# A change to a kernel

A Trainium2 kernel in raw Bass. Each change is traced through the code before it is run; then its result is given, and at the end why.

## The inputs

The reference program's inputs, by name, type and shape:

~~~text
L0_attn_X: float32 [8, 1024, 128]
L0_attn_W_Q: float32 [128, 128]
L0_attn_W_K: float32 [128, 128]
L0_attn_W_V: float32 [128, 128]
L0_ffn_router_w: float32 [128, 8]
L0_ffn_router_b: float32 [8]
L0_ffn_we_gate: float32 [8, 128, 128]
L0_ffn_we_up: float32 [8, 128, 128]
L0_ffn_we_down: float32 [8, 128, 128]
L1_attn_W_Q: float32 [128, 1024]
L1_attn_W_K: float32 [128, 1024]
L1_attn_W_V: float32 [128, 1024]
L1_attn_gn_weight: float32 [128]
L1_attn_gn_bias: float32 [128]
L1_ffn_Wg: float32 [128, 32]
L1_ffn_W1: float32 [32, 128, 64]
L1_ffn_W2: float32 [32, 64, 128]
L1_ffn_W3: float32 [32, 128, 64]
L1_ffn_Ws1: float32 [128, 128]
L1_ffn_Ws2: float32 [128, 128]
L1_ffn_Ws3: float32 [128, 128]
~~~

## The kernel

This version passes the check below. Parts that the changes do not touch are left out, as marked.

~~~python
import numpy as np
import concourse.bass as bass
from concourse import mybir
from contextlib import ExitStack
F32 = mybir.dt.float32
BF16 = mybir.dt.bfloat16
U32 = mybir.dt.uint32
I32 = mybir.dt.int32
ALU = mybir.AluOpType
ACT = mybir.ActivationFunctionType
AX = mybir.AxisListType
P = 128
B, T, D = 8, 1024, 128
NT = T // P
HALF = NT // 2
BANK = 512
EPS = 1e-5
E0, F0, K0 = 8, 128, 2
E1, F1, K1 = 32, 64, 4
CAP = 4 * (B * T * K1) // E1
H = 8
GAMMA = 0.96875
ROPE = 64
GROUPS = 16
GW = D // GROUPS
GRP = 4
# ... lines 27 to 29 left out
YK = 16
XE, YE = 3, 3
HB = BANK // D
def constants():
# ... lines 34 to 40 stand in the diff
    grow = GAMMA ** (np.arange(T, dtype=np.float64))
    return {
        "c_ident": np.eye(P, dtype=np.float32),
        "c_cos": tiles(cos),
# ... lines 45 to 50 left out
        "c_iota": np.tile(np.arange(E1, dtype=np.float32), (P, 1)),
    }
def two_layer_block(nc, a, out):
    ctx = ExitStack()
    with ctx:
        def sb(name, shape, dt=F32):
            return ctx.enter_context(nc.sbuf_tensor(name, shape, dt))
        signals = []
        def signal(name):
            signals.append(ctx.enter_context(nc.semaphore(name)))
            return signals[-1]
        class Chain:
            def __init__(self, signal, eng):
                self.sem, self.eng, self.n = signal, eng, 0
            def link(self, ins):
                self.n += 1
# ... lines 67 to 73 stand in the diff
        ones_h = sb("ones_h", [P, P], BF16)
        decay = sb("decay", [P, NT])
        undecay = sb("undecay", [P, NT])
        iota = sb("iota", [P, E1])
# ... lines 78 to 94 left out
        yk = sb("yk", [P, YK, D])
# ... lines 96 to 102 left out
        lg = sb("lg", [P, NT, E1])
        top = sb("top", [P, NT, 8])
# ... lines 105 to 112 stand in the diff
        esum = sb("esum", [P, NT])
        rsum = sb("rsum", [P, NT])
        wk = [sb(f"wk{i}", [P, NT, K1]) for i in range(3)]
        running = sb("running", [P, E1])
        ranks_sb = sb("ranks_sb", [P, NT * E1 + E1])
# ... lines 118 to 123 left out
        ones = sb("ones", [P, E1])
# ... lines 125 to 129 left out
        ecol = sb("ecol", [P, 1])
        etab = [sb(f"etab{i}", [1, n], I32) for i, n in enumerate((TILES0, TILES1))]
        rQT = qT = sb("qT", [P, T])
        rKT = kT = sb("kT", [P, T])
        v0 = sb("v0", [P, NT, D])
        pr = [sb(f"pr{i}", [P, T]) for i in range(2)]
        pT = [sb(f"pT{i}", [P, T]) for i in range(2)]
        nmx = sb("nmx", [P, NT])
        den = sb("den", [P, NT])
        rden = sb("rden", [P, NT])
# ... lines 140 to 158 stand in the diff
        psum = ctx.enter_context(nc.psum_tensor("psum", [P, 8 * BANK], F32))
        bank = [psum[:, i * BANK:(i + 1) * BANK] for i in range(8)]
# ... lines 161 to 167 left out
        e_back = [[ctx.enter_context(nc.semaphore(f"e_back{i}_{j}")) for j in range(NT)] for i in range(2)]
        dve_done = signal("dve_done")
# ... lines 170 to 183 left out
        r_read = [signal(f"r_read{i}") for i in range(2)]
        r_col = [signal(f"r_col{i}") for i in range(2)]
        r_row = [signal(f"r_row{i}") for i in range(2)]
        r_tab = [signal(f"r_tab{i}") for i in range(2)]
# ... lines 188 to 203 left out
        m_gu = signal("m_gu")
        m_sg = signal("m_sg")
        m_hm = signal("m_hm")
# ... lines 207 to 210 left out
        m_sum = [signal(f"m_sum{i}") for i in range(2)]
        m_g = [signal(f"m_g{i}") for i in range(2)]
        z_gu = signal("z_gu")
        z_s = signal("z_s")
        z_h = signal("z_h")
        z_d = signal("z_d")
        z_y = signal("z_y")
# ... lines 218 to 223 stand in the diff
        t_tT = signal("t_tT")
        t_q = signal("t_q")
        t_a = signal("t_a")
        t_am = signal("t_am")
        t_g = signal("t_g")
        t_gs = signal("t_gs")
        t_o = signal("t_o")
# ... lines 231 to 237 stand in the diff
        rows_in = [nc.dram_tensor(f"rows_in{i}", (n * P, D), F32, kind="Internal").ap() for i, n in enumerate(n_tiles)]
        rows_out = [nc.dram_tensor(f"rows_out{i}", (n * P, D), F32, kind="Internal").ap() for i, n in enumerate(n_tiles)]
        rows_zero = ctx.enter_context(nc.semaphore("rows_zero"))
        n_zero = sum(n_tiles) // NT
        groups_of = lambda *layers: [(layer, i) for layer in layers for i in range(n_tiles[layer] // GRP)]
        y_store = out.rearrange("b (t p) d -> p (b t) d", p=P)
        x_load = a["L0_attn_X"].rearrange("b (t p) d -> p (b t) d", p=P)
        gu, dn, wr, experts = [gu0, gu1], [dn0, dn1], [wr0, wr1], [E0, E1]
# ... lines 246 to 254 stand in the diff
            eng.sem_inc(counted, 1)
        def turns(eng, turn):
            turn(0, 0, False, True)
            with eng.Fori(0, B // 2 - 1) as pair:
                turn(pair * 2 + 1, 1, True, True)
# ... lines 260 to 265 stand in the diff
        def _(sp):
            loads = [
                (ident[:], a["c_ident"]), (cos[:], a["c_cos"]), (sin[:], a["c_sin"]), (causal[:], a["c_causal"]),
                (before, a["c_before"]), (decay[:], a["c_decay"]), (undecay[:], a["c_undecay"]),
# ... lines 270 to 285 left out
            for dst, src in loads:
                sp.dma_start(dst, src).then_inc(s_w, 16)
# ... lines 288 to 290 left out
            for rows, n in zip(rows_in, n_tiles):
                for k in range(n // NT):
                    sp.dma_start(rows[k * T:(k + 1) * T, :].rearrange("(p r) d -> p (r d)", p=P),
                                 acc[:].rearrange("p t d -> p (t d)")).then_inc(rows_zero, 16)
# ... lines 295 to 321 left out
        def _(pool):
            nc.gpsimd.memset(ones_h[:], 1.0).then_inc(s_const, 1)
            nc.gpsimd.memset(eps[:], EPS).then_inc(s_const, 1)
            nc.gpsimd.memset(running[:], 0.0).then_inc(s_const, 1)
            nc.gpsimd.memset(acc[:], 0.0).then_inc(s_const, 1)
            nc.gpsimd.memset(ones[:], 1.0).then_inc(s_const, 1)
            pool.wait_ge(s_w, 16 * n_loads)
            pool.wait_ge(rows_zero, 16 * n_zero)
            def send(layer, par, n):
                at = slots[layer * (1 + par)]
                nc.gpsimd.indirect_dma_start(rows_in[layer], bass.IndirectOffsetOnAxis(ap=at[:, n:n + 1], axis=0),
                                             xn[layer][:, n % NT, :], None).then_inc(e_sent[layer], 16)
# ... lines 334 to 336 left out
            def fetch(layer, par, t):
                at, ring = slots[layer * (1 + par)], YK // chosen[layer]
                if t >= ring:
                    pool.wait_ge(m_sum[layer], t - ring + 1)
                for k in range(chosen[layer]):
                    n = k * NT + t
                    nc.gpsimd.indirect_dma_start(yk[:, t % ring * chosen[layer] + k, :], None, rows_out[layer],
                                                 bass.IndirectOffsetOnAxis(ap=at[:, n:n + 1], axis=0)
                                                 ).then_inc(e_back[layer][t], 16)
            def turn(b, par, prev, more):
                pool.wait_ge(r_slot[0], 1)
                for n in range(K0 * NT):
                    send(0, 0, n)
                answers_stored(len(groups_of(0)))
                for t in range(NT):
                    fetch(0, 0, t)
# ... lines 353 to 373 stand in the diff
                assert numbers == list(range(numbers[0], numbers[-1] + 1))
# ... lines 375 to 381 left out
        def _(act):
# ... lines 383 to 385 left out
            def transposed(layer):
                for h in range(2):
                    act.wait_ge(xT_ps[layer], h + 1)
                    nc.scalar.copy(xT[:, h * BANK:(h + 1) * BANK], bank[h]).then_inc(xT_sb[layer], 1)
# ... lines 390 to 394 left out
            def mixture(work, between):
                for i in range(len(work) + 3):
                    if i < len(work):
# ... lines 398 to 400 left out
                        nc.scalar.copy(xeT[:, i % 2, :], bank[0]).then_inc(m_xT, 1)
                    if 1 <= i <= len(work):
                        k = i - 1
# ... lines 404 to 410 stand in the diff
                        k = i - 3
                        layer, g = work[k]
# ... lines 413 to 415 left out
                        nc.scalar.copy(ye[k % YE][:].rearrange("p t d -> p (t d)"), bank[4 + k % 2]).then_inc(m_y, 1)
# ... lines 417 to 420 left out
            def mixture_silu(layer, h):
                act.wait_ge(m_sum[layer], (h + 1) * HALF)
                half = acc[:, h * HALF:(h + 1) * HALF, :]
                nc.scalar.activation(half, half, ACT.Silu).then_inc(m_g[layer], 1)
            def shared(par):
                for h in range(2):
# ... lines 427 to 433 stand in the diff
                                   bank[6 + h]).then_inc(z_y, 1)
# ... lines 435 to 437 left out
            def silu_v(i):
                for h in range(2):
                    act.wait_ge(t_proj, 6 * i + 5 + h)
# ... lines 441 to 446 stand in the diff
                    act.wait_ge(t_g, 2 * (i - 1))
                nc.scalar.activation(rQ[i % 2][:], rp[:, 0, :], ACT.Silu).then_inc(t_q, 1)
# ... lines 449 to 451 left out
            def turn(b, par, prev, more):
                transposed(0)
                for j in range(4):
                    act.wait_ge(a_proj, j + 1)
                    dst, h = (qT, kT)[j // 2], j % 2
                    nc.scalar.activation(dst[:, h * BANK:(h + 1) * BANK], bank[2 + j], ACT.Copy,
                                         scale=float(D) ** -0.5 if j < 2 else 1.0).then_inc(a_qk, 1)
                if prev:
                    group_norm()
                for q in range(NT):
# ... lines 462 to 470 left out
                    nc.scalar.copy(pT[q % 2][:, BANK:], bank[5]).then_inc(a_pTa, 1)
# ... lines 472 to 480 left out
                else:
                    mixture(groups_of(0), lambda i: None)
                    mixture_silu(0, 0)
                    mixture_silu(0, 1)
# ... lines 485 to 490 stand in the diff
                    for j in range(4):
                        act.wait_ge(t_t, 4 * i + j + 1)
# ... lines 493 to 504 stand in the diff
            turns(act, turn)
            group_norm()
            mixture(groups_of(1), lambda i: None)
            mixture_silu(1, 0)
            mixture_silu(1, 1)
        @block.vector
        def _(dve):
            chain = Chain(dve_done, dve)
            link = chain.link
            tt = nc.vector.tensor_tensor
            dve.wait_ge(s_w, 16 * n_loads)
            nc.vector.tensor_copy(before_h[:], before).then_inc(s_const, 1)
# ... lines 517 to 524 left out
            def ln_norm(n, src):
                dve.wait_ge(ln_std[n], 1)
                link(nc.vector.reciprocal(rstd[:], std[:]))
                for t in range(NT):
                    nc.vector.tensor_scalar(xn[n % 2][:, t, :], src[:, t, :], mv[:, t, 0:1], rstd[:, t:t + 1],
                                            ALU.subtract, ALU.mult).then_inc(ln_xn[n], 1)
            def router_logits(layer, b):
                n = experts[layer]
                dve.wait_ge(r_lg[layer], 1)
                ps = bank[7][:, 0:NT * n].rearrange("p (t e) -> p t e", e=n)
# ... lines 535 to 540 left out
            def router_choose(layer, b):
                n, k = experts[layer], chosen[layer]
                for t in range(NT):
                    ins = nc.vector.max(top[:, t, :], lg[:, t, 0:n])
                link(ins)
                largest = top[:, :, 0:1]
# ... lines 547 to 556 stand in the diff
                m = NT * n
                if k == 2:
                    tt(mask_h[:, 0:m], hot[:, 0, 0:m], hot[:, 1, 0:m], ALU.add).then_inc(r_mask[layer], 1)
                else:
                    link(tt(pick[:, 0:2, 0:m], hot[:, 0:2, 0:m], hot[:, 2:4, 0:m], ALU.add))
                    tt(mask_h[:, 0:m], pick[:, 0, 0:m], pick[:, 1, 0:m], ALU.add).then_inc(r_mask[layer], 1)
            def router_slots(layer, par):
# ... lines 564 to 570 stand in the diff
                link(nc.vector.tensor_single_scalar(tiles_i[:, 0:n], tot_i[:, 0:n], 7, ALU.logical_shift_right))
                link(nc.vector.tensor_copy(ntile[:, 0:n], tiles_i[:, 0:n]))
                link(nc.vector.tensor_tensor_scan(endt[:, 0:n], ones[:, 0:n], ntile[:, 0:n], 0.0, ALU.mult, ALU.add))
                link(nc.vector.tensor_scalar(below[:, 0:n], endt[:, 0:n], part[:, 0:1], None, ALU.is_le))
# ... lines 575 to 580 stand in the diff
                last = nc.vector.scalar_tensor_tensor(wide(val), tiled(base), float(P), rank, ALU.mult, ALU.add)
                if layer == 1:
                    link(tt(wide(seen), rank, tiled(running), ALU.add))
                    link(nc.vector.tensor_scalar(seen[:], seen[:], float(CAP), DROP, ALU.is_ge, ALU.mult))
# ... lines 585 to 590 stand in the diff
                if layer == 1:
                    link(nc.vector.tensor_scalar(over[:], slot[:], DROP, None, ALU.is_ge))
                    nc.vector.scalar_tensor_tensor(slots[1 + par][:], over[:], -DROP, slot[:], ALU.mult, ALU.add).then_inc(r_slot[1], 1)
                else:
                    nc.vector.tensor_copy(slots[0][:, 0:k * NT], slot[:, 0:k * NT]).then_inc(r_slot[0], 1)
            def router_weights(layer, par):
                n, k = experts[layer], chosen[layer]
                dve.wait_ge(r_ex[layer], 1)
                among = ex[:, :, E1:E1 + k] if layer == 0 else ex[:, :, 0:n]
                link(nc.vector.tensor_reduce(esum[:], among, AX.X, ALU.add))
                link(nc.vector.reciprocal(rsum[:], esum[:]))
                w = wk[layer * (1 + par)][:, :, 0:k]
                link(tt(w, ex[:, :, E1:E1 + k], rsum[:].unsqueeze(2).to_broadcast([P, NT, k]), ALU.mult))
                if layer == 1:
                    dve.wait_ge(r_slot[1], 1)
                    link(nc.vector.tensor_scalar(over[:], over[:], -1.0, 1.0, ALU.mult, ALU.add))
# ... lines 607 to 613 stand in the diff
                    if i < len(work):
# ... lines 615 to 621 stand in the diff
                        k = i - 1
                        f = W[work[k][0]]
                        dve.wait_ge(m_t, k + 1)
                        if k >= 2:
                            dve.wait_ge(m_d, k - 1)
# ... lines 627 to 648 stand in the diff
                dve.wait_ge(m_g[layer], h + 1)
                link(tt(half(acc), half(acc), half(s[par]), ALU.mult))
                tt(half(dst[par]), half(acc), half(x[par]), ALU.add).then_inc(ready, 1)
                dve.wait_ge(ready, h + 1)
# ... lines 653 to 660 stand in the diff
                link(tt(grp(gdev), r3, one(gsum), ALU.subtract))
# ... lines 662 to 668 stand in the diff
                link(tt(ret[par][:], gdev.rearrange("p (t d) -> p t d", d=D), every(gnw), ALU.mult))
                link(tt(ret[par][:], ret[par][:], every(gnb), ALU.add))
            grp = lambda v: v.rearrange("p (g w) -> p g w", w=GW)
            one = lambda v: v[:].unsqueeze(2).to_broadcast([P, NT * GROUPS, GW])
# ... lines 673 to 707 stand in the diff
                dve.wait_ge(t_o, i + 1)
                nc.vector.tensor_scalar(ret[par][:, c, :], bank[7][:, 0:D], undecay[:, c:c + 1], None, ALU.mult).then_inc(t_od, 1)
            dve.wait_ge(x_first, 16)
            ln_stats(2, x[0])
# ... lines 712 to 718 stand in the diff
                    nc.vector.tensor_copy(v0[:, h * HALF:(h + 1) * HALF, :].rearrange("p t d -> p (t d)"), bank[h]).then_inc(a_v, 1)
                for q in range(NT + 2):
# ... lines 721 to 724 left out
                    if 1 <= q <= NT:
# ... lines 726 to 729 left out
                        nc.vector.tensor_copy(pT[r % 2][:, 0:BANK], bank[4]).then_inc(a_pTd, 1)
                        dve.wait_ge(a_p, r + 1)
                        link(nc.vector.reciprocal(rden[:, r:r + 1], den[:, r:r + 1]))
                    if q >= 2:
                        r = q - 2
                        dve.wait_ge(a_o, r + 1)
# ... lines 736 to 748 stand in the diff
                    def between(i):
                        if i in SUM0:
                            sum_tiles(0, 0, SUM0.index(i), back0)
# ... lines 752 to 770 left out
                for i in range(NT):
                    for j in range(4):
                        if i + 1 < NT:
                            rope(i + 1, j)
                        if j < 2:
# ... lines 776 to 793 stand in the diff
                    ln_norm(0, x[1 - par])
# ... lines 795 to 802 stand in the diff
                end_block(1, (B - 1) % 2, h)
        @block.tensor
        def _(pe):
            mm, transpose = nc.tensor.matmul, nc.tensor.transpose
            pe.wait_ge(s_w, 16 * n_loads)
            pe.wait_ge(s_const, 6)
            def columns(z, n, w=P):
                return z[:, n * w:(n + 1) * w]
            def transposed(layer, ln=None):
                for h in range(2):
                    for t in range(HALF):
                        if ln is not None:
                            pe.wait_ge(ln, h * HALF + t + 1)
# ... lines 816 to 818 left out
            def router(layer, b):
                n = experts[layer]
                for t in range(NT):
                    ins = mm(columns(bank[7], t, n), columns(xT, t), wr[layer][:], start=True, stop=True)
                ins.then_inc(r_lg[layer], 1)
            def ranks(layer, b):
# ... lines 825 to 841 stand in the diff
                    layer, g = work[i]
                    _, expert[i] = nc.values_load_multi_w_load_instructions(
                        etab[layer][0:1, g * GRP:(g + 1) * GRP], engines=[mybir.EngineType.PE], min_val=0,
                        max_val=(experts[layer] - 1) * D,
                        skip_runtime_bounds_check_because="router_slots keeps every tile's expert within the experts")
                def rows(i):
# ... lines 848 to 850 left out
                    for t in range(GRP):
                        ins = transpose(columns(bank[0], t), xe[i % XE][:, t, :], ident[:])
                    ins.then_inc(m_x, 1)
# ... lines 854 to 864 stand in the diff
                        ins = mm(columns(ps, t, 2 * f), columns(xeT[:, i % 2, :], t), weights[:, bass.ds(at, 2 * f)],
                                 start=True, stop=True)
                    ins.then_inc(m_gu, 1)
                def hidden(i):
                    f = W[work[i][0]]
                    pe.wait_ge(m_hm, i + 1)
# ... lines 871 to 886 left out
                read_experts(0)
# ... lines 888 to 897 stand in the diff
                        read_experts(i + 1)
            def shared():
                for h in range(2):
                    mm(bank[2 + 2 * h], gus[:, 0, :], columns(xT, h, BANK), start=True, stop=True)
                    mm(bank[3 + 2 * h], gus[:, 1, :], columns(xT, h, BANK), start=True, stop=True).then_inc(z_gu, 1)
                pe.wait_ge(r_ev[1], 1)
                for h in range(2):
                    pe.wait_ge(z_h, h + 1)
# ... lines 906 to 908 left out
            def turn(b, par, prev, more):
                transposed(0, None if prev else ln_xn[2])
                router(0, b)
                for j in range(4):
                    mm(bank[2 + j], wqkv0[:, j // 2, :], columns(xT, j % 2, BANK), start=True, stop=True).then_inc(a_proj, 1)
# ... lines 914 to 954 left out
                pe.wait_ge(r_tab[0], 1)
# ... lines 956 to 959 left out
                def project(i, j):
                    n = 6 * i + j
                    if n >= 2:
                        before_j = (j - 2) % 6
                        bi = i if j >= 2 else i - 1
# ... lines 965 to 971 stand in the diff
                    q_or_k, h = j % 2, j // 2
                    pe.wait_ge(t_rope, 4 * i + 2 * q_or_k + h + 1)
                    if 4 * i + j >= 2:
                        pe.wait_ge(t_tT, 4 * i + j - 1)
                    for k in range(HB):
                        ins = transpose(columns(bank[2 + q_or_k], k), columns(rp[:, q_or_k, :], h * HB + k), ident[:])
# ... lines 978 to 1007 stand in the diff
                    for m in range(H):
                        mm(bank[7][:, 0:D], columns(rKT, m), columns(rS[i % 2], m), start=m == 0, stop=False)
                def within(i):
# ... lines 1011 to 1017 stand in the diff
                pe.wait_ge(z_y, 2)
                for j in range(4):
                    transpose_half(0, j)
                for i in range(NT):
# ... lines 1022 to 1025 left out
                    for j in range(6):
# ... lines 1027 to 1041 stand in the diff
_INS = ['L0_attn_X', 'L0_attn_W_Q', 'L0_attn_W_K', 'L0_attn_W_V', 'L0_ffn_router_w', 'L0_ffn_router_b',
# ... lines 1043 to 1056 left out
~~~

## The check

Each version is built for the chip and then run in the instruction-level simulator with its race detector on. The run must end, and the outputs must be finite and agree with the reference within bounds. A version can fail by a data race, a semaphore race, a deadlock, NaN or inf, wrong values, a read of memory that it has not written, or a refusal by the build. The simulator fills memory that was never written with NaN and refuses most reads of bytes that still belong to an earlier tile.

## Change 1, to the kernel above

~~~diff
--- before.py
+++ after.py
@@ -34,7 +34,7 @@
     pos = np.arange(T, dtype=np.float32)
     inv = (1.0 / 10000.0 ** (np.arange(0, ROPE, 2, dtype=np.float32) / ROPE)).astype(np.float32)
     ang = np.repeat(pos[:, None] * inv[None, :], 2, axis=-1).astype(np.float64)
-    cos = np.concatenate([np.cos(ang), np.ones((T, D - ROPE))], axis=1)
+    cos = np.cos(ang)
     sin = np.sin(ang) * np.where(np.arange(ROPE) % 2 == 0, -1.0, 1.0)
     tiles = lambda a: np.ascontiguousarray(a.reshape(NT, P, -1).transpose(1, 0, 2).astype(np.float32))
     p = np.arange(P)
@@ -67,7 +67,7 @@
                 ins.then_inc(self.sem, 1)
                 self.eng.wait_ge(self.sem, self.n)
         ident = sb("ident", [P, P])
-        cos = sb("cos", [P, NT, D])
+        cos = sb("cos", [P, NT, ROPE])
         sin = sb("sin", [P, NT, ROPE])
         causal = sb("causal", [P, P])
         before_h = sb("before_h", [P, P], BF16)
@@ -105,8 +105,8 @@
         tix = sb("tix", [P, NT, 8], U32)
         tif = sb("tif", [P, NT, 8])
         hot = sb("hot", [P, K1, NT * E1])
+        pick = sb("pick", [P, K1, NT * E1])
         acc = sb("acc", [P, NT, D])
-        pick = acc[:].rearrange("p (k t) d -> p k (t d)", k=K1)
         mask_h = sb("mask_h", [P, NT * E1], BF16)
         le = sb("le", [P, NT, E1 + K1])
         ex = sb("ex", [P, NT, E1 + K1])
@@ -140,19 +140,18 @@
         xe = [sb(f"xe{i}", [P, GRP, D]) for i in range(XE)]
         xeT, sg, hm, hT = [sb(name, [P, 2, GRP * P]) for name in ("xeT", "sg", "hm", "hT")]
         ye = [sb(f"ye{i}", [P, GRP, D]) for i in range(YE)]
-        zs = sb("zs", [P, BANK])
-        zT = [sb(f"zT{i}", [P, BANK]) for i in range(2)]
+        zs = sg[:, 0, :]
+        zT = [hm[:, i, :] for i in range(2)]
         rp = sb("rp", [P, 2, H * D])
         rsn = sb("rsn", [P, HB, ROPE])
         rQ = pr
         rV = pT
-        rVs = [sb(f"rVs{i}", [P, H * D]) for i in range(2)]
         rA = v0[:].rearrange("p t d -> p (t d)")
         before = sg[:, 0, 0:P]
         rS = [v[:].rearrange("p t d -> p (t d)") for v in (sg, hm)]
         gsum = sb("gsum", [P, NT * GROUPS])
-        gdev = rVs[0][:]
-        gsq = rVs[1][:]
+        g_beside = [v[:].rearrange("p t d -> p (t d)") for v in (sg, hm)]
+        g_behind = [rQT[:], rKT[:]]
         gvar = sb("gvar", [P, NT * GROUPS])
         gstd = sb("gstd", [P, NT * GROUPS])
         grs = sb("grs", [P, NT * GROUPS])
@@ -218,6 +217,7 @@
         x1_ready = signal("x1_ready")
         t_proj = signal("t_proj")
         t_rope = signal("t_rope")
+        t_raw = signal("t_raw")
         t_v = signal("t_v")
         t_vs = signal("t_vs")
         t_t = signal("t_t")
@@ -231,7 +231,7 @@
         t_od = signal("t_od")
         g_var = signal("g_var")
         g_std = signal("g_std")
-        ranks_ps = [bank[7], bank[6]]
+        ranks_ps = bank[7]
         n_loads = 29
         n_tiles = [TILES0, TILES1]
         chosen = [K0, K1]
@@ -246,9 +246,11 @@
         W = [F0, F1]
         CHUNK = lambda i: NT - 1 - i
         def gate_up_ps(work, n):
-            layer, f = work[n][0], W[work[n][0]]
-            ps = psum[:, BANK:3 * BANK] if layer == 0 else bank[1 + n % 2]
-            return ps.rearrange("p (t u f) -> p t u f", u=2, f=f), f
+            layer = work[n][0]
+            f = W[layer]
+            first = 1 + n % 2 if layer else (1, 6)[n % 2]
+            ps = psum[:, first * BANK:(first + GRP * 2 * f // BANK) * BANK]
+            return ps, ps.rearrange("p (t u f) -> p t u f", u=2, f=f)
         def end_turn(eng, b):
             eng.drain().then_inc(turn_over, 1)
             eng.wait_ge(turn_next, b + 1)
@@ -260,6 +262,7 @@
                 turn(pair * 2 + 2, 0, True, True)
             turn(B - 1, 1, True, False)
         SUM0, SILU0, END0 = (12, 14), (14, 16), (15, 17)
+        SUM1, SILU1, END1 = ((1, 0), (3, 1)), (2, 4), ((2, 3), (4, 3))
         STATS1, ROOT1, NORM1 = 17, 19, 20
         block = ctx.enter_context(nc.Block())
         @block.sync
@@ -353,21 +356,23 @@
                 if prev:
                     pool.wait_ge(x1_ready, 2)
                     answers_stored(len(groups_of(0, 1)))
+                    for t in range(3):
+                        fetch(1, 1 - par, t)
                 for i in range(NT):
                     pool.wait_ge(t_v, 2 * i + 2)
                     if i >= 2:
                         pool.wait_ge(t_o, i - 1)
                     c = CHUNK(i)
-                    nc.gpsimd.tensor_scalar(rVs[i % 2][:], rV[i % 2][:], decay[:, c:c + 1], 1.0,
+                    nc.gpsimd.tensor_scalar(rV[i % 2][:], rV[i % 2][:], decay[:, c:c + 1], 1.0,
                                             ALU.mult, ALU.mult).then_inc(t_vs, 1)
-                    if prev and i < NT // 2:
-                        fetch(1, 1 - par, 2 * i)
-                        fetch(1, 1 - par, 2 * i + 1)
-                    if i >= NT // 2:
-                        if i == NT // 2:
+                    if prev and i < 3:
+                        for t in ((3,), (4, 5), (6, 7))[i]:
+                            fetch(1, 1 - par, t)
+                    if i >= 3:
+                        if i == 3:
                             pool.wait_ge(r_slot[1], 1)
-                        for n in range(K1 * NT // (NT // 2)):
-                            send(1, par, (i - NT // 2) * (K1 * NT // (NT // 2)) + n)
+                        for n in range((i - 3) * 7, min((i - 2) * 7, K1 * NT)):
+                            send(1, par, n)
                 pool.wait_ge(turn_over, 4 * b + 4)
                 pool.sem_inc(counted, 1)
                 numbers = sorted(s.num for s in signals)
@@ -404,7 +409,7 @@
                         act.wait_ge(m_gu, k + 1)
                         if k >= 2:
                             act.wait_ge(m_hm, k - 1)
-                        ps, f = gate_up_ps(work, k)
+                        ps, f = gate_up_ps(work, k)[1], W[work[k][0]]
                         nc.scalar.activation(sg[:, k % 2, 0:GRP * f].rearrange("p (t f) -> p t f", f=f),
                                              ps[:, :, 0, :], ACT.Silu).then_inc(m_sg, 1)
                     if i >= 3:
@@ -427,7 +432,7 @@
                     act.wait_ge(z_gu, h + 1)
                     if h:
                         act.wait_ge(z_h, h)
-                    nc.scalar.activation(zs[:], bank[2 + 2 * h], ACT.Silu).then_inc(z_s, 1)
+                    nc.scalar.activation(zs, bank[2 + 2 * h], ACT.Silu).then_inc(z_s, 1)
                 for h in range(2):
                     act.wait_ge(z_d, h + 1)
                     nc.scalar.copy(z[par][:, h * HALF:(h + 1) * HALF, :].rearrange("p t d -> p (t d)"),
@@ -441,6 +446,11 @@
                     if i >= 2:
                         act.wait_ge(t_vs, i - 1)
                     nc.scalar.activation(rV[i % 2][:, h * BANK:(h + 1) * BANK], bank[h], ACT.Silu).then_inc(t_v, 1)
+            def take_half(i, j):
+                act.wait_ge(t_proj, 6 * i + j + 1)
+                if i:
+                    act.wait_ge(t_t, 4 * i)
+                nc.scalar.copy(rp[:, j // 2, (j % 2) * BANK:(j % 2 + 1) * BANK], bank[j % 2]).then_inc(t_raw, 1)
             def silu_q(i):
                 act.wait_ge(t_rope, 4 * i + 2)
                 if i >= 2:
@@ -485,6 +495,8 @@
                     layernorm(1)
                 transposed(1)
                 shared(par)
+                for j in range(4):
+                    take_half(0, j)
                 silu_q(0)
                 silu_v(0)
                 for i in range(NT):
@@ -493,12 +505,14 @@
                         dst, h = (rQT, rKT)[j % 2], j // 2
                         nc.scalar.activation(dst[:, h * BANK:(h + 1) * BANK], bank[2 + j % 2], ACT.Silu).then_inc(t_tT, 1)
                     if i + 1 < NT:
+                        for j in range(4):
+                            take_half(i + 1, j)
                         silu_q(i + 1)
                         silu_v(i + 1)
                     if i == 1:
                         router_exp(1)
-                    if prev and i in (3, 5):
-                        mixture_silu(1, (i - 3) // 2)
+                    if prev and i in SILU1:
+                        mixture_silu(1, SILU1.index(i))
                 if more:
                     layernorm(0)
                 end_turn(act, b)
@@ -547,10 +561,14 @@
                 if layer == 1:
                     tt(le[:, :, 0:n], lg[:, :, 0:n], largest.to_broadcast([P, NT, n]), ALU.subtract)
                 tt(le[:, :, E1:E1 + k], top[:, :, 0:k], largest.to_broadcast([P, NT, k]), ALU.subtract).then_inc(r_le[layer], 1)
+            def router_index(layer, b):
+                n, k = experts[layer], chosen[layer]
                 for t in range(NT):
                     ins = nc.vector.max_index(tix[:, t, :], top[:, t, :], lg[:, t, 0:n])
                 link(ins)
                 link(nc.vector.tensor_copy(tif[:], tix[:]))
+            def router_hot(layer, b):
+                n, k = experts[layer], chosen[layer]
                 link(tt(hot[:, 0:k, 0:NT * n].rearrange("p k (t e) -> p k t e", e=n),
                         iota[:, 0:n].unsqueeze(1).unsqueeze(1).to_broadcast([P, k, NT, n]),
                         tif[:, :, 0:k].rearrange("p t k -> p k t").unsqueeze(3).to_broadcast([P, k, NT, n]), ALU.is_equal))
@@ -564,7 +582,7 @@
                 n, k = experts[layer], chosen[layer]
                 m = NT * n
                 dve.wait_ge(r_rank[layer], 1)
-                nc.vector.tensor_copy(ranks_sb[:, 0:m + n], ranks_ps[layer][:, 0:m + n]).then_inc(r_read[layer], 1)
+                nc.vector.tensor_copy(ranks_sb[:, 0:m + n], ranks_ps[:, 0:m + n]).then_inc(r_read[layer], 1)
                 dve.wait_ge(r_read[layer], 1)
                 total = ranks_sb[:, m:m + n]
                 link(nc.vector.tensor_scalar(tot_i[:, 0:n], total, float(P - 1), None, ALU.add))
@@ -575,6 +593,10 @@
                 link(nc.vector.tensor_reduce(ecol[:], below[:, 0:n], AX.X, ALU.add))
                 nc.vector.tensor_scalar(ecol[:], ecol[:], float(n - 1), None, ALU.min).then_inc(r_col[layer], 1)
                 link(tt(base[:, 0:n], endt[:, 0:n], ntile[:, 0:n], ALU.subtract))
+            def router_values(layer):
+                n, k = experts[layer], chosen[layer]
+                m = NT * n
+                total = ranks_sb[:, m:m + n]
                 rank = ranks_sb[:, 0:m].rearrange("p (t e) -> p t e", e=n)
                 tiled = lambda v: v[:, 0:n].unsqueeze(1).to_broadcast([P, NT, n])
                 wide = lambda v: v[:, 0:m].rearrange("p (t e) -> p t e", e=n)
@@ -585,6 +607,9 @@
                     link(tt(val[:], val[:], seen[:], ALU.add))
                     last = tt(running[:], running[:], total, ALU.add)
                 link(last)
+            def router_pick(layer, par):
+                n, k = experts[layer], chosen[layer]
+                m = NT * n
                 link(tt(pick[:, 0:k, 0:m], hot[:, 0:k, 0:m], val[:, 0:m].unsqueeze(1).to_broadcast([P, k, m]), ALU.mult))
                 link(nc.vector.tensor_reduce(slot[:, 0:k * NT].rearrange("p (k t) -> p k t", k=k),
                                              pick[:, 0:k, 0:m].rearrange("p k (t e) -> p k t e", e=n), AX.X, ALU.add))
@@ -607,7 +632,7 @@
                     link(tt(w, w, over[:].rearrange("p (k t) -> p t k", k=k), ALU.mult))
             def expert_table(layer):
                 dve.wait_ge(r_row[layer], 1)
-                nc.vector.tensor_scalar(etab[layer][:], ranks_ps[layer][0:1, 0:n_tiles[layer]], float(D), None,
+                nc.vector.tensor_scalar(etab[layer][:], ranks_ps[0:1, 0:n_tiles[layer]], float(D), None,
                                         ALU.mult).then_inc(r_tab[layer], 1)
             def mixture(work, between):
                 for i in range(len(work) + 1):
@@ -615,7 +640,7 @@
                         dve.wait_ge(m_sg, i + 1)
                         if i >= 2:
                             dve.wait_ge(m_t, i - 1)
-                        ps, f = gate_up_ps(work, i)
+                        ps, f = gate_up_ps(work, i)[1], W[work[i][0]]
                         v = lambda q: q[:, i % 2, 0:GRP * f].rearrange("p (t f) -> p t f", f=f)
                         tt(v(hm), v(sg), ps[:, :, 1, :], ALU.mult).then_inc(m_hm, 1)
                     if i:
@@ -627,22 +652,22 @@
                         nc.vector.tensor_copy(hT[0:f, k % 2, :], bank[3][0:f, :]).then_inc(m_hT, 1)
                     between(i)
             def sum_tiles(layer, par, h, back):
-                for t in range(h * HALF, (h + 1) * HALF):
-                    sum_tile(layer, par, t, back)
-            def sum_tile(layer, par, t, back):
                 k = chosen[layer]
-                dve.wait_ge(e_back[layer][t], back)
                 for j in range(k):
-                    w = wk[layer * (1 + par)][:, t, j:j + 1]
-                    src = yk[:, t % (YK // k) * k + j, :]
-                    if j == 0 and layer == 0:
-                        ins = nc.vector.tensor_scalar(acc[:, t, :], src, w, None, ALU.mult)
-                    else:
-                        ins = nc.vector.scalar_tensor_tensor(acc[:, t, :], src, w, z[par][:, t, :] if j == 0 else acc[:, t, :],
-                                                             ALU.mult, ALU.add)
+                    for t in range(h * HALF, (h + 1) * HALF):
+                        if j == 0:
+                            dve.wait_ge(e_back[layer][t], back)
+                        w = wk[layer * (1 + par)][:, t, j:j + 1]
+                        src = yk[:, t % (YK // k) * k + j, :]
+                        if j == 0 and layer == 0:
+                            ins = nc.vector.tensor_scalar(acc[:, t, :], src, w, None, ALU.mult)
+                        else:
+                            ins = nc.vector.scalar_tensor_tensor(acc[:, t, :], src, w, z[par][:, t, :] if j == 0 else acc[:, t, :],
+                                                                 ALU.mult, ALU.add)
+                        if j == k - 1:
+                            ins.then_inc(m_sum[layer], 1)
                     if j < k - 1:
                         link(ins)
-                ins.then_inc(m_sum[layer], 1)
             def end_block(layer, par, h):
                 half = lambda v: v[:, h * HALF:(h + 1) * HALF, :]
                 s, dst, ready = (z, x, x1_ready) if layer == 0 else (ret, z, y_ready)
@@ -653,8 +678,9 @@
             def shared():
                 for h in range(2):
                     dve.wait_ge(z_s, h + 1)
-                    tt(zT[h][:], zs[:], bank[3 + 2 * h], ALU.mult).then_inc(z_h, 1)
-            def group_norm_1(par):
+                    tt(zT[h], zs, bank[3 + 2 * h], ALU.mult).then_inc(z_h, 1)
+            def group_norm_1(par, work):
+                gdev, gsq = work
                 r3 = grp(ret[par][:].rearrange("p t d -> p (t d)"))
                 link(nc.vector.tensor_reduce(gsum[:], r3, AX.X, ALU.add))
                 link(nc.vector.tensor_scalar(gsum[:], gsum[:], 1.0 / GW, None, ALU.mult))
@@ -662,7 +688,8 @@
                 link(tt(gsq, gdev, gdev, ALU.mult))
                 link(nc.vector.tensor_reduce(gvar[:], grp(gsq), AX.X, ALU.add))
                 nc.vector.tensor_scalar(gvar[:], gvar[:], 1.0 / GW, None, ALU.mult).then_inc(g_var, 1)
-            def group_norm_2(par):
+            def group_norm_2(par, work):
+                gdev, gsq = work
                 dve.wait_ge(g_std, 1)
                 link(nc.vector.reciprocal(grs[:], gstd[:]))
                 link(tt(grp(gdev), grp(gdev), one(grs), ALU.mult))
@@ -673,35 +700,30 @@
             every = lambda v: v[:].unsqueeze(1).to_broadcast([P, NT, D])
             def rope(i, j):
                 c = CHUNK(i)
-                dve.wait_ge(t_proj, 6 * i + j + 1)
-                src = bank[j % 2].rearrange("p (h d) -> p h d", h=HB)
-                dst = rp[:, j // 2, (j % 2) * BANK:(j % 2 + 1) * BANK].rearrange("p (h d) -> p h d", h=HB)
-                if i:
-                    if j < 2:
-                        dve.wait_ge(t_q, i)
-                    dve.wait_ge(t_t, 4 * i)
-                tt(dst, src, cos[:, c, :].unsqueeze(1).to_broadcast([P, HB, D]), ALU.mult)
-                swapped = bank[j % 2].rearrange("p (h i two) -> p h i two", h=HB, two=2)[:, :, 0:ROPE // 2, ::-1]
+                dve.wait_ge(t_raw, 4 * i + j + 1)
+                x = rp[:, j // 2, (j % 2) * BANK:(j % 2 + 1) * BANK].rearrange("p (h d) -> p h d", h=HB)[:, :, 0:ROPE]
+                pairs = lambda v: v.rearrange("p h (i two) -> p h i two", two=2)
+                swapped = pairs(x)[:, :, :, ::-1]
                 sn = sin[:, c, :].rearrange("p (i two) -> p i two", two=2).unsqueeze(1).to_broadcast([P, HB, ROPE // 2, 2])
-                link(tt(rsn[:].rearrange("p h (i two) -> p h i two", two=2), swapped, sn, ALU.mult))
-                tt(dst[:, :, 0:ROPE], dst[:, :, 0:ROPE], rsn[:], ALU.add).then_inc(t_rope, 1)
+                link(tt(pairs(rsn[:]), swapped, sn, ALU.mult))
+                link(tt(x, x, cos[:, c, :].unsqueeze(1).to_broadcast([P, HB, ROPE]), ALU.mult))
+                tt(x, x, rsn[:], ALU.add).then_inc(t_rope, 1)
                 dve.wait_ge(t_rope, 4 * i + j + 1)
             def causal_part(i, h):
                 dve.wait_ge(t_a, 2 * i + h + 1)
                 if i:
                     dve.wait_ge(t_o, i)
                 tt(rA[:, h * BANK:(h + 1) * BANK].rearrange("p (h k) -> p h k", h=HB),
-                   bank[4 + h].rearrange("p (h k) -> p h k", h=HB),
+                   bank[4].rearrange("p (h k) -> p h k", h=HB),
                    causal[:].unsqueeze(1).to_broadcast([P, HB, P]), ALU.mult).then_inc(t_am, 1)
             def add_state(i, h):
-                n = 2 * i + h + 1
                 half = slice(h * BANK, (h + 1) * BANK)
-                dve.wait_ge(t_g, n)
+                dve.wait_ge(t_g, 2 * i + h + 1)
                 if i == 0:
-                    ins = nc.vector.tensor_copy(rS[1][:, half], bank[6])
+                    ins = nc.vector.tensor_copy(rS[1][:, half], bank[5 + h])
                 else:
                     dve.wait_ge(t_gs, 2 * i)
-                    ins = tt(rS[(i + 1) % 2][:, half], rS[i % 2][:, half], bank[6], ALU.add)
+                    ins = tt(rS[(i + 1) % 2][:, half], rS[i % 2][:, half], bank[5 + h], ALU.add)
                 ins.then_inc(t_gs, 1)
             def retained(i, par):
                 c = CHUNK(i)
@@ -712,7 +734,7 @@
             ln_norm(2, x[0])
             def turn(b, par, prev, more):
                 if prev:
-                    group_norm_1(1 - par)
+                    group_norm_1(1 - par, g_beside)
                 router_logits(0, b)
                 for h in range(2):
                     dve.wait_ge(a_proj, 5 + h)
@@ -736,13 +758,17 @@
                         nc.vector.tensor_scalar(z[par][:, r, :], bank[6][:, 0:D], rden[:, r:r + 1], None, ALU.mult).then_inc(a_od, 1)
                     if q == 0:
                         router_choose(0, b)
+                        router_index(0, b)
+                        router_hot(0, b)
                     if q == 2:
                         router_slots(0, 0)
+                        router_values(0)
+                        router_pick(0, 0)
                     if q == 3:
                         expert_table(0)
                         router_weights(0, 0)
                     if q == 5 and prev:
-                        group_norm_2(1 - par)
+                        group_norm_2(1 - par, g_beside)
                 dve.wait_ge(a_od, NT)
                 back0 = b * (16 * K0) + 16 * K0
                 if prev:
@@ -776,18 +802,27 @@
                             causal_part(i, j)
                         elif i + 1 < NT:
                             add_state(i, j - 2)
+                        if (i, j) == (0, 0):
+                            router_choose(1, b)
+                        if (i, j) == (0, 1):
+                            router_index(1, b)
+                        if (i, j) == (0, 2):
+                            router_hot(1, b)
+                        if (i, j) == (1, 2):
+                            router_slots(1, par)
+                        if (i, j) == (1, 3):
+                            router_values(1)
+                        if (i, j) == (2, 0):
+                            router_pick(1, par)
+                        if (i, j) == (2, 1):
+                            router_weights(1, par)
+                        if (i, j) == (2, 2):
+                            expert_table(1)
+                        if prev and (i, j) in SUM1:
+                            sum_tiles(1, 1 - par, SUM1.index((i, j)), b * (16 * K1))
+                        if prev and (i, j) in END1:
+                            end_block(1, 1 - par, END1.index((i, j)))
                     retained(i, par)
-                    if i == 0:
-                        router_choose(1, b)
-                    if i == 1:
-                        router_slots(1, par)
-                        router_weights(1, par)
-                    if i == 2:
-                        expert_table(1)
-                    if prev and i in (2, 4):
-                        sum_tiles(1, 1 - par, (i - 2) // 2, b * (16 * K1))
-                    if prev and i in (4, 6):
-                        end_block(1, 1 - par, (i - 4) // 2)
                 if more:
                     dve.wait_ge(x_in, 16)
                     ln_stats(0, x[1 - par])
@@ -795,8 +830,8 @@
                 end_turn(dve, b)
                 chain.n = 0
             turns(dve, turn)
-            group_norm_1((B - 1) % 2)
-            group_norm_2((B - 1) % 2)
+            group_norm_1((B - 1) % 2, g_behind)
+            group_norm_2((B - 1) % 2, g_behind)
             mixture(groups_of(1), lambda i: None)
             for h in range(2):
                 sum_tiles(1, (B - 1) % 2, h, B * (16 * K1))
@@ -825,17 +860,17 @@
                 n = experts[layer]
                 m = NT * n
                 pe.wait_ge(r_mask[layer], 1)
-                mm(ranks_ps[layer][:, 0:m], before_h[:], mask_h[:, 0:m], start=True, stop=False)
+                mm(ranks_ps[:, 0:m], before_h[:], mask_h[:, 0:m], start=True, stop=False)
                 for j in range(1, NT):
-                    mm(ranks_ps[layer][:, j * n:m], ones_h[:], mask_h[:, 0:m - j * n], start=False, stop=j == NT - 1)
+                    mm(ranks_ps[:, j * n:m], ones_h[:], mask_h[:, 0:m - j * n], start=False, stop=j == NT - 1)
                 for t in range(NT):
-                    ins = mm(ranks_ps[layer][:, m:m + n], ones_h[:], columns(mask_h, t, n), start=t == 0, stop=t == NT - 1)
+                    ins = mm(ranks_ps[:, m:m + n], ones_h[:], columns(mask_h, t, n), start=t == 0, stop=t == NT - 1)
                 ins.then_inc(r_rank[layer], 1)
             def expert_row(layer):
                 n = n_tiles[layer]
                 pe.wait_ge(r_read[layer], 1)
                 pe.wait_ge(r_col[layer], 1)
-                mm(ranks_ps[layer][0:1, 0:n], ecol[:], ident[:, 0:n], start=True, stop=True).then_inc(r_row[layer], 1)
+                mm(ranks_ps[0:1, 0:n], ecol[:], ident[:, 0:n], start=True, stop=True).then_inc(r_row[layer], 1)
             def mixture(work):
                 expert = {}
                 def read_experts(i):
@@ -854,11 +889,10 @@
                 def gate_and_up(i):
                     layer, g = work[i]
                     pe.wait_ge(m_xT, i + 1)
-                    ring = 1 if 0 in (layer, work[i - 1][0]) else 2
-                    if i >= ring:
-                        pe.wait_ge(m_hm, i - ring + 1)
+                    if i >= 2:
+                        pe.wait_ge(m_hm, i - 1)
                     f = W[layer]
-                    ps = psum[:, BANK:3 * BANK] if layer == 0 else bank[1 + i % 2]
+                    ps = gate_up_ps(work, i)[0]
                     weights = gu[layer][:].rearrange("p e f -> p (e f)")
                     for t in range(GRP):
                         at = expert[i][t] * 2 if layer == 0 else expert[i][t]
@@ -888,10 +922,10 @@
                 for i in range(len(work) + 3):
                     if i < len(work):
                         rows(i)
+                    if 1 <= i <= len(work):
+                        gate_and_up(i - 1)
                     if 2 <= i < len(work) + 2:
                         hidden(i - 2)
-                    if 1 <= i <= len(work):
-                        gate_and_up(i - 1)
                     if i >= 3:
                         answers(i - 3)
                     if i + 1 < len(work):
@@ -965,7 +999,7 @@
                         if before_j >= 4:
                             pe.wait_ge(t_v, 2 * bi + before_j - 3)
                         else:
-                            pe.wait_ge(t_rope, 4 * bi + before_j + 1)
+                            pe.wait_ge(t_raw, 4 * bi + before_j + 1)
                     mm(bank[j % 2], columns(xT, CHUNK(i)),
                                  wqkv1[:, j // 2, (j % 2) * BANK:(j % 2 + 1) * BANK], start=True, stop=True).then_inc(t_proj, 1)
                 def transpose_half(i, j):
@@ -978,30 +1012,29 @@
                     ins.then_inc(t_t, 1)
                 def products(i, h):
                     pe.wait_ge(t_tT, 4 * i + 2 * h + 2)
-                    if i:
-                        pe.wait_ge(t_am, 2 * (i - 1) + h + 1)
+                    if 2 * i + h:
+                        pe.wait_ge(t_am, 2 * i + h)
                     for k in range(HB):
                         m = h * HB + k
-                        ins = mm(columns(bank[4 + h], k), columns(rQT, m), columns(rKT, m), start=True, stop=True)
+                        ins = mm(columns(bank[4], k), columns(rQT, m), columns(rKT, m), start=True, stop=True)
                     ins.then_inc(t_a, 1)
                 def state(i, h):
-                    n = 2 * i + h
                     pe.wait_ge(t_q, i + 1)
                     pe.wait_ge(t_vs, i + 1)
-                    if n:
-                        pe.wait_ge(t_gs, n)
-                    if i == 2 and h == 0:
-                        pe.wait_ge(r_read[1], 1)
-                    if i == 3 and h == 0:
-                        pe.wait_ge(r_tab[1], 1)
+                    if i:
+                        pe.wait_ge(t_gs, 2 * (i - 1) + h + 1)
                     for k in range(HB):
                         m = h * HB + k
-                        ins = mm(columns(bank[6], k), columns(rQ[i % 2], m), columns(rVs[i % 2], m), start=True, stop=True)
+                        ins = mm(columns(bank[5 + h], k), columns(rQ[i % 2], m), columns(rV[i % 2], m), start=True, stop=True)
                     ins.then_inc(t_g, 1)
                 def across(i):
                     if i:
                         pe.wait_ge(t_gs, 2 * i)
                         pe.wait_ge(t_od, i)
+                        if i == 1:
+                            pe.wait_ge(r_read[1], 1)
+                        if i == 2:
+                            pe.wait_ge(r_tab[1], 1)
                     else:
                         pe.wait_ge(r_ev[1], 1)
                         return
@@ -1011,7 +1044,7 @@
                     pe.wait_ge(t_vs, i + 1)
                     pe.wait_ge(t_am, 2 * i + 2)
                     for m in range(H):
-                        ins = mm(bank[7][:, 0:D], columns(rA, m), columns(rVs[i % 2], m), start=(i == 0 and m == 0), stop=m == H - 1)
+                        ins = mm(bank[7][:, 0:D], columns(rA, m), columns(rV[i % 2], m), start=(i == 0 and m == 0), stop=m == H - 1)
                     ins.then_inc(t_o, 1)
                 for j in range(6):
                     project(0, j)
@@ -1027,15 +1060,15 @@
                         if more:
                             project(i + 1, j)
                         steps[j]()
+                        if (i, j) in ((1, 1), (2, 1)):
+                            pe.wait_ge(t_od, i)
+                        if (i, j) == (1, 1):
+                            ranks(1, b)
+                        if (i, j) == (2, 1):
+                            expert_row(1)
                     if more:
                         for j in range(4):
                             transpose_half(i + 1, j)
-                    if i == 1:
-                        pe.wait_ge(t_gs, 4)
-                        ranks(1, b)
-                    if i == 2:
-                        pe.wait_ge(t_gs, 6)
-                        expert_row(1)
                 end_turn(pe, b)
             turns(pe, turn)
             mixture(groups_of(1))
~~~

### Trace

1. The hunks in order.
- `cos` loses its ones half; its buffer becomes [P, NT, ROPE].
- `pick` gets its own buffer. `zs`/`zT` move onto `sg`/`hm`. `rVs` goes, and `rV` is scaled in place. Group norm scratch becomes `g_beside` (`sg`, `hm`) or `g_behind` (`qT`, `kT`).
- `t_raw` is new; `ranks_ps` is bank 7 for both layers.
- `gate_up_ps`: layer 0 uses banks 1-2 or 6-7, layer 1 bank 1 or 2.
- Pool: three fetches move before the loop; sends go seven per trip from i=3.
- ACT: `take_half` copies the projections to `rp`; `SILU1` is (2, 4).
- DVE: the router is split and spread over (i, j); `sum_tiles` is interchanged; `rope` works in place.
- PE: `products` in bank 4, `state` in banks 5 and 6; ranks at (1,1), expert row at (2,1); `gate_and_up` moves before `hidden`.

2. Space. `cos` frees 2 KiB, `rVs` 8, `zs` 2 and `zT` 4 KiB per partition; `pick` adds 4*256*4 = 4 KiB. Use falls by 12 KiB.

3. `cos`/`rope`. `ang` is (1024, 64), so `tiles(cos)` is (128, 8, 64), matching the buffer. Columns 64..127 of each head, once multiplied by one, are now just copied by `take_half`. `rope` reads swapped `x` into `rsn` under `link`, multiplies `x` by cos under `link`, then adds, so the swap reads unscaled data. Each `rope` ends waiting for its own `t_rope`, which protects `rsn`.

4. Could `take_half(i)` overwrite `rp` in use? Beside DVE's `rope`, its readers are PE transposes of i-1, covered by `act.wait_ge(t_t, 4 * i)`, and `silu_q(i-1)`, which comes before `silu_v(i-1)` on ACT: that raises the `t_v` for which `project(i, 0)` waits before it raises the `t_proj` that `take_half(i, j)` waits for. DVE's last write precedes `t_rope`, which PE waits on before `t_t`. `project` n waits for evacuation of n-2: j=2 gives `t_raw` 4i+1, j=0 gives `t_v` 2(i-1)+1. Banks 0 and 1 are safe.

5. In-place `rV`: PE now reads it, while `silu_v(i)` still waits, beside its `t_proj`, only `act.wait_ge(t_vs, i - 1)`. Does ACT overwrite `rV[0]` at i=2 before `within(0)` has read it? `take_half(2, ...)` earlier on ACT waits `t_t` 8, the transposes of chunk 1, which PE issues after all steps of chunk 0, `within(0)` included. The skill's TensorE page says matmuls complete in program order, so `t_t` 8 covers it. Pool scales after `t_v` 2i+2 and PE reads after `t_vs` i+1. That suspicion closes.

6. State and product banks. `products(i,h)` waits `t_am` 2i+h, exactly the preceding half in bank 4. `state(i,h)` waits `t_gs` 2(i-1)+h+1, the add that read bank 5+h. At i=0, bank 5 was read by shared's second half (`z_h` 2) and bank 6 by `z_y`; PE waits for both. `add_state(0)` overwrites `hm`, which held `zT`: its `t_g` follows shared's matmuls on PE.

7. Bank 7 at layer 1. Ranks at (1,1) wait `t_od` 1, so `retained(0)` has read; `mask_h` comes from `router_hot` at (0,2). Columns used are 256+32 = 288, under 512. `across(1)` waits `r_read[1]`. The row at (2,1) waits `t_od` 2, and `across(2)` waits `r_tab[1]`. Cycle? DVE reaches `router_slots` at (1,2) after `causal_part(1,1)`, and `ranks` depends on neither. `expert_table` is at (2,2), whose `add_state(2,0)` needs `state(2,0)`, which does not wait for `r_tab`. No cycle.

8. Layer 1 sums. DVE at (1,0) needs `e_back` of t=0..3. Pool fetches 0,1,2 before its loop and 3 at i=0; fetch 4 waits `m_sum` 1, fed by that sum. (2,3) waits `m_g` 1 from ACT's end of i=2, which needs `project(3,5)`; PE reaches it using `r_tab`, `t_gs` 4 and `t_od` 2, all earlier on DVE. (4,3) works likewise. Sends: trips 3..7 cover 0..31, the last being 28..31, and `r_slot[1]` comes at (2,0).

9. `sum_tiles`: each j runs four tiles, then `link` on the last. DVE is FIFO, so that completion stands for the earlier three, and `m_sum` rises on each tile's last j. `pick` no longer shares `acc`, so the sum at (1,0) in `acc` survives `router_pick` at (2,0).

10. Group norm in `sg`/`hm`: does ACT write `sg` in the mixture before `group_norm_2` at q=5 has read it? ACT's first write waits `m_gu`, after PE's attention output for tile 7, which takes the `pT` copy DVE issues at q=8, after q=5. The tail's `g_behind` lies after the turn barrier, away from mixture buffers.

11. `gate_up_ps` parity. `gate_and_up(n)` waits `m_hm` n-1, so item n-2 is free but n-1 may be live. Even layer 0 uses banks 1-2, and an odd layer 1 item after it would use bank 2. The zeroing by `n // NT` suggests tile counts in multiples of 8, hence even group counts. The last layer 0 item is then odd (6-7) and the first layer 1 item takes bank 1, provided layer 0 comes first, as `SUM0` at 12 suggests. The tile counts are in left-out lines.

12. First use of banks 6-7 by `gate_and_up(1)`. It has no `m_hm` wait and now runs before `hidden(0)`. Bank 7's earlier reader is covered by `pe.wait_ge(r_tab[0], 1)`. Bank 6's is the `a_od` read for r=7 at q=9, which DVE performs after `a_o` 8. Printed PE lines show no wait on `a_od` NT; the attention lines on PE are left out, so whether one is there cannot be read. This is a possible bank 6 race, not a shown one.

13. Reordering `gate_and_up` before `hidden`: step s waits `m_hm` s-2 and then s-1; DVE's item k waits `m_t` k-1, from `hidden(k-2)`. Nothing waits forward.

14. Weighing. Every printed reuse has its wait. The riskiest new access with a printed close is `silu_v` over `rV`, held by `act.wait_ge(t_t, 4 * i)`. The residues are bank 6 in step 12 and the bank handover in step 11, whose deciding lines are absent. A pass is the likelier forecast, with a data race next.

Verdict before the run: it passes the check (chance of passing: 60 in 100).

### Result

The version passed the check.

## Why change 1 passed

A near version failed with a data race:

~~~text
RaceCondition: Single-core race (core 0)
WRITE(sg) without proper synchronization with prior op READ(sg) which is DVE instruction #3252, but this WRITE is only synchronized with DVE instructions through #3249.
Prior Instruction I-7164 : DVE TensorTensor wait:S[dve_done]>=7 out=[dt.float32@ret1_set:[[1024, 128], [1, 1024]]] in=[dt.float32@sg_set:[[1024, 128], [1, 1024]], dt.float32@gnw_set:[[128, 128], [0, 8], [1, 128]]] op=AluOpType.mult  update:S[dve_done]++1
Current Instruction I-3712 : ACT Activation wait:S[m_gu]>=1 out=[dt.float32@sg_set:[[1024, 128], [1, 256]]] in=[dt.float32@psum_set+512:[[4096, 128], [128, 4], [1, 64]], 0, 1, 0] func=ActivationFunctionType.Silu  update:S[m_sg]++1
~~~

From that version to this one:

~~~diff
--- before.py
+++ after.py
@@ -151,6 +151,6 @@
         rS = [v[:].rearrange("p t d -> p (t d)") for v in (sg, hm)]
         gsum = sb("gsum", [P, NT * GROUPS])
-        gdev = sg[:].rearrange("p t d -> p (t d)")
-        gsq = hm[:].rearrange("p t d -> p (t d)")
+        g_beside = [v[:].rearrange("p t d -> p (t d)") for v in (sg, hm)]
+        g_behind = [rQT[:], rKT[:]]
         gvar = sb("gvar", [P, NT * GROUPS])
         gstd = sb("gstd", [P, NT * GROUPS])
@@ -680,5 +680,6 @@
                     dve.wait_ge(z_s, h + 1)
                     tt(zT[h], zs, bank[3 + 2 * h], ALU.mult).then_inc(z_h, 1)
-            def group_norm_1(par):
+            def group_norm_1(par, work):
+                gdev, gsq = work
                 r3 = grp(ret[par][:].rearrange("p t d -> p (t d)"))
                 link(nc.vector.tensor_reduce(gsum[:], r3, AX.X, ALU.add))
@@ -688,5 +689,6 @@
                 link(nc.vector.tensor_reduce(gvar[:], grp(gsq), AX.X, ALU.add))
                 nc.vector.tensor_scalar(gvar[:], gvar[:], 1.0 / GW, None, ALU.mult).then_inc(g_var, 1)
-            def group_norm_2(par):
+            def group_norm_2(par, work):
+                gdev, gsq = work
                 dve.wait_ge(g_std, 1)
                 link(nc.vector.reciprocal(grs[:], gstd[:]))
@@ -733,5 +735,5 @@
             def turn(b, par, prev, more):
                 if prev:
-                    group_norm_1(1 - par)
+                    group_norm_1(1 - par, g_beside)
                 router_logits(0, b)
                 for h in range(2):
@@ -767,5 +769,5 @@
                         router_weights(0, 0)
                     if q == 5 and prev:
-                        group_norm_2(1 - par)
+                        group_norm_2(1 - par, g_beside)
                 dve.wait_ge(a_od, NT)
                 back0 = b * (16 * K0) + 16 * K0
@@ -829,6 +831,6 @@
                 chain.n = 0
             turns(dve, turn)
-            group_norm_1((B - 1) % 2)
-            group_norm_2((B - 1) % 2)
+            group_norm_1((B - 1) % 2, g_behind)
+            group_norm_2((B - 1) % 2, g_behind)
             mixture(groups_of(1), lambda i: None)
             for h in range(2):
~~~

The near version's break was the group-norm scratch, moved from the removed `rVs` onto `sg` and `hm`, of which ACT writes `sg`. `g_beside` views `sg` and `hm`; in the mixture ACT writes `sg[:, k % 2, 0:GRP * f]` after only `act.wait_ge(m_gu, k + 1)` and, from k=2, `m_hm`. Neither names a group-norm read.

Inside a turn the last `gdev` reader runs in `group_norm_2` at `if q == 5 and prev:`, ahead of DVE's later `pT` copies, which PE's attention takes before the mixture starts; PE's lines for that are left out. After the last turn there is no attention between: `group_norm_2` is followed directly by `mixture(groups_of(1), ...)`, while on PE `mixture(groups_of(1))` directly follows `turns(pe, turn)`. The line that keeps this right is `group_norm_2((B - 1) % 2, g_behind)`, with `g_behind = [rQT[:], rKT[:]]`; the printed mixture lines write neither.

The near version's message fits that tail: I-7164 reads `sg` times `gnw` into `ret1`, and (B - 1) % 2 is 1; I-3712 is the first Silu, `m_gu`>=1, with 64-wide gates, the layer 1 shape. ACT was synchronized only through DVE #3249, before read #3252. The deciding rule, that a write must be synchronized with another engine's prior read of the same bytes of a buffer, comes from the message.

The trace in hindsight. The forecast was right. Step 10 decided it, through "The tail's `g_behind` lies after the turn barrier, away from mixture buffers", though it did not spell out that `sg` would race there. Its in-turn argument holds on the printed DVE order: tile 7's `pT` copy comes at q=8, after q=5; the PE attention lines it also relies on are left out.

Steps 11 and 12 rested on left-out lines, the tile counts and PE's attention waits, and said so. The pass settles for this checker the doubt of step 12 about bank 6 and the layer 0 to layer 1 bank handover of step 11; on a chip both are not run.

To carry over. When scratch is moved onto buffers shared with another engine, check each call site separately: the work that separates the last read from the next write in the loop may be missing after the last turn.
